# A change to a kernel

A Trainium2 kernel in Tile. Each change is traced through the code before it is run; then its result is given, and at the end why.

## The inputs

The reference program's inputs, by name, type and shape:

~~~text
L0_attn_x: float32 [8, 256, 256]
L0_attn_Wq: float32 [256, 256]
L0_attn_bq: float32 [256]
L0_attn_Wk: float32 [64, 256]
L0_attn_bk: float32 [64]
L0_attn_Wv: float32 [64, 256]
L0_attn_bv: float32 [64]
L0_attn_Wo: float32 [256, 256]
L0_attn_bo: float32 [256]
L0_attn_q_gain: float32 [16]
L0_ffn_router_w: float32 [8, 256]
L0_ffn_gate_w: float32 [8, 512, 256]
L0_ffn_up_w: float32 [8, 512, 256]
L0_ffn_down_w: float32 [8, 256, 512]
~~~

## The kernel

This version passes the check below.

~~~python
from contextlib import ExitStack
from itertools import chain
import concourse.bass as bass
import concourse.tile as tile
from concourse import mybir
from concourse.masks import make_identity
from concourse._compat import with_exitstack
F32 = mybir.dt.float32
F16 = mybir.dt.float16
F32R = mybir.dt.float32r
BF = mybir.dt.bfloat16
I32 = mybir.dt.int32
AF = mybir.ActivationFunctionType
ALU = mybir.AluOpType
AX = mybir.AxisListType
PS = bass.MemoryType.PSUM
B, S, D = 8, 256, 256
T = B * S
NT = T // 128
H, KVH, HD = 16, 4, 16
E, I = 8, 512
LN_EPS = 1e-5
RMS_EPS = 1.1920929e-07
TOP_P = 0.9
QKV = D + 2 * KVH * HD
def rsqrt(nc, pool, v, n, name):
    y = pool.tile([128, n], F32, name=name + "_y")
    t = pool.tile([128, n], F32, name=name + "_t")
    nc.vector.tensor_scalar(y.bitcast(I32), v.bitcast(I32), 1, None, ALU.logical_shift_right)
    nc.vector.tensor_scalar(
        y.bitcast(I32), y.bitcast(I32), -1.0, float(0x5F3759DF), ALU.mult, ALU.add
    )
    for _ in range(3):
        nc.vector.tensor_tensor(t, y, y, ALU.mult)
        nc.vector.scalar_tensor_tensor(t, t, -0.5, v, ALU.mult, ALU.mult)
        nc.vector.scalar_tensor_tensor(y, t, 1.5, y, ALU.add, ALU.mult)
    return y
G = 2
TG = T // G
NG = TG // 128
CAP = 432
NJ = (CAP + 127) // 128
NH4 = NJ * 4
XW = D + E
R1 = 2
HB = 6
GL = 3
TN = (4, 6)
@with_exitstack
def macaron_kernel(ctx: ExitStack, tc: tile.TileContext, x, wqkvT, bqkv, woT, bo, q_gain,
                   rwT, wpack, rope, tri, upper, iota, tokid, out):
    nc = tc.nc
    def matmul(*args, **kw):
        tc.keep_in_program_order(nc.tensor.matmul(*args, **kw))
    def transpose(*args, **kw):
        tc.keep_in_program_order(nc.tensor.transpose(*args, **kw))
    cp = ctx.enter_context(tc.tile_pool(name="const", bufs=1))
    dp = ctx.enter_context(tc.tile_pool(name="dram", bufs=1, space=bass.MemoryType.DRAM))
    pfm = ctx.enter_context(tc.tile_pool(name="pfm", bufs=2, space=PS))
    pgu = ctx.enter_context(tc.tile_pool(name="pgu", bufs=2, space=PS))
    pfr = ctx.enter_context(tc.tile_pool(name="pfr", bufs=2, space=PS))
    pbk = ctx.enter_context(tc.tile_pool(name="pbk", bufs=2, space=PS))
    rp = ctx.enter_context(tc.tile_pool(name="r_s", bufs=1))
    xrp = ctx.enter_context(tc.tile_pool(name="r_x", bufs=2))
    gp = ctx.enter_context(tc.tile_pool(name="f_g", bufs=2))
    hp = ctx.enter_context(tc.tile_pool(name="f_h", bufs=HB))
    thp = ctx.enter_context(tc.tile_pool(name="f_t", bufs=2))
    yp = ctx.enter_context(tc.tile_pool(name="f_y", bufs=4))
    wgp = ctx.enter_context(tc.tile_pool(name="w_g", bufs=4))
    wdp = ctx.enter_context(tc.tile_pool(name="w_d", bufs=5))
    x0 = ExitStack()
    xp = x0.enter_context(tc.tile_pool(name="x0", bufs=1))
    xin = [xp.tile([128, NG, D], F32, name=f"xin{g}") for g in range(G)]
    def load_x(g):
        for h in range(4):
            r0 = g * TG + h * 256
            (nc.scalar if g or h % 2 else nc.sync).dma_start(
                xin[g][:, 2 * h:2 * h + 2, :], x[r0:r0 + 256, :].rearrange("(t p) d -> p t d", p=128))
    load_x(0)
    rw_sb = cp.tile([128, 2, E], F32, name="rw_sb")
    nc.sync.dma_start(rw_sb, rwT.rearrange("(c p) e -> p c e", p=128))
    ident = cp.tile([128, 128], F32, name="ident")
    make_identity(nc, ident)
    identr = cp.tile([128, 128], F32R, name="identr")
    nc.gpsimd.tensor_copy(identr, ident)
    identb = cp.tile([128, 128], BF, name="identb")
    nc.gpsimd.tensor_copy(identb, ident)
    io = cp.tile([128, 32], F16, name="io")
    up_b = cp.tile([128, 128], BF, name="up_b")
    one_b = cp.tile([128, 128], BF, name="one_b")
    nc.gpsimd.memset(one_b, 1.0)
    tkid = cp.tile([128, NG], F32, name="tkid")
    msk = cp.tile([128, 128], BF, name="msk")
    w3h = cp.tile([128, 2, QKV], F32R, name="w3h")
    w3l = cp.tile([128, 2, QKV], F32R, name="w3l")
    woh = cp.tile([128, 2, D], F32R, name="woh")
    wol = cp.tile([128, 2, D], F32R, name="wol")
    bb = cp.tile([128, QKV], F32, name="bb")
    bob = cp.tile([128, D], F32, name="bob")
    gn = cp.tile([128, H], F32, name="gn")
    cs = cp.tile([128, 2, 2, HD], F32, name="cs")
    with tc.tile_pool(name="ld", bufs=1) as lp:
        iof = lp.tile([128, 32], F32, name="iof")
        nc.gpsimd.dma_start(iof, iota.to_broadcast([128, 32]))
        nc.gpsimd.tensor_copy(io, iof)
        upf = lp.tile([128, 128], F32, name="upf")
        nc.gpsimd.dma_start(upf, upper)
        nc.gpsimd.tensor_copy(up_b, upf)
        nc.gpsimd.dma_start(tkid, tokid)
    def attention_consts(lp):
        mf = lp.tile([128, 128], F32, name="mf")
        nc.scalar.dma_start(mf, tri)
        nc.vector.tensor_copy(msk, mf)
        w3 = lp.tile([128, 2, QKV], F32, name="w3")
        nc.scalar.dma_start(w3, wqkvT.rearrange("(c p) n -> p c n", p=128))
        wo = lp.tile([128, 2, D], F32, name="wo")
        nc.scalar.dma_start(wo, woT.rearrange("(c p) n -> p c n", p=128))
        nc.scalar.dma_start(bb, bqkv.to_broadcast([128, QKV]))
        nc.scalar.dma_start(bob, bo.to_broadcast([128, D]))
        nc.scalar.dma_start(gn, q_gain.to_broadcast([128, H]))
        nc.scalar.dma_start(cs, rope.rearrange("(t p) s d -> p t s d", p=128))
        nc.vector.tensor_scalar(gn, gn, HD ** -0.5, None, ALU.mult)
        for w, h_, l_ in ((w3, w3h, w3l), (wo, woh, wol)):
            nc.scalar.copy(h_, w)
            nc.vector.tensor_tensor(l_, w, h_.bitcast(F32), ALU.subtract)
    wsc_h = dp.tile([E, 128, 3072], F32, name="wsc_h")
    wsc_l = dp.tile([E, 128, 3072], F32, name="wsc_l")
    acc = [[dp.tile([TG, D], F32, name=f"acc{f}_{g}") for g in range(G)] for f in range(2)]
    xnd = [[dp.tile([TG, XW], F32, name=f"xnd{f}_{g}") for g in range(G)] for f in range(2)]
    cnts = cp.tile([128, 2 * G, E], F32, name="cnts")
    def layernorm(srcs, dsts, spread=False):
        n = len(srcs)
        mv = rp.tile([128, n, 2], F32, name="ln_mv", tag=f"ln_mv{n}", bufs=2)
        for i in range(n):
            st = rp.tile([128, 6], F32, name="ln_st", bufs=2)
            nc.vector.bn_stats(st, srcs[i])
            nc.vector.bn_aggr(mv[:, i, :], st)
        v = rp.tile([128, n], F32, name="ln_v", tag=f"ln_v{n}", bufs=2)
        nc.vector.tensor_scalar(v, mv[:, :, 1], LN_EPS, None, ALU.add)
        r = rsqrt(nc, rp, v, n, f"ln{n}")
        if spread:
            nb = rp.tile([128, n], F32, name="ln_nb", tag=f"ln_nb{n}", bufs=2)
            nc.vector.scalar_tensor_tensor(nb, mv[:, :, 0], -1.0, r, ALU.mult, ALU.mult)
        for i in range(n):
            if spread and i % 2:
                nc.scalar.activation(dsts[i], srcs[i], AF.Identity, bias=nb[:, i:i + 1],
                                     scale=r[:, i:i + 1])
            else:
                nc.vector.tensor_scalar(dsts[i], srcs[i], mv[:, i, 0:1], r[:, i:i + 1],
                                        ALU.subtract, ALU.mult)
    def bank():
        return pfr.tile([128, 512], F32, name="fr")
    def bbank(dt=F32):
        return pbk.tile([128, 512], dt, name="bk")
    def fbank():
        return pfm.tile([128, 512], F32, name="fm")
    def logits(xr, k, lgs, i, bank=bank):
        tp = bank()
        tpv = tp[:, :256].rearrange("p (c n) -> p c n", c=2)
        for c in range(2):
            transpose(tpv[:, c, :], xr[:, k, c * 128:(c + 1) * 128], ident)
        xf = rp.tile([128, 2, 128], F32, name="xf", bufs=2)
        nc.scalar.copy(xf, tpv)
        yield 0.22, 0.9
        lg = tp[:, 256:256 + E]
        for c in range(2):
            matmul(lg, xf[:, c, :], rw_sb[:, c, :], start=c == 0, stop=c == 1)
        nc.vector.tensor_copy(lgs[:, i, :], lg)
        yield 0.4, 0.3
    idxs = {}
    tanhs = []
    def rows_out(f, g, i, n, xr, eng=nc.sync):
        eng.dma_start(
            xnd[f][g][i * 128:(i + n) * 128, :D].rearrange("(t p) d -> p t d", p=128), xr)
    def top_p(lgs, n):
        mx = rp.tile([128, NG], F32, name="mx")[:, :n]
        nc.vector.tensor_reduce(mx, lgs, AX.X, ALU.max)
        p = rp.tile([128, NG, E], F32, name="p")[:, :n]
        nc.vector.tensor_tensor(p, lgs, mx.unsqueeze(2).to_broadcast([128, n, E]), ALU.subtract)
        nc.scalar.activation(p, p, AF.Exp)
        sm = rp.tile([128, NG], F32, name="sm")[:, :n]
        nc.vector.tensor_reduce(sm, p, AX.X, ALU.add)
        rs = rp.tile([128, NG], F32, name="rs")[:, :n]
        nc.vector.reciprocal(rs, sm)
        nc.vector.tensor_tensor(p, p, rs.unsqueeze(2).to_broadcast([128, n, E]), ALU.mult)
        bf = rp.tile([128, NG, E, E], F32, name="bf")[:, :n]
        for e in range(E):
            if e > 0:
                nc.vector.tensor_tensor(bf[:, :, e, :e], p[:, :, :e],
                                        p[:, :, e:e + 1].to_broadcast([128, n, e]), ALU.is_ge)
            nc.vector.tensor_tensor(bf[:, :, e, e:], p[:, :, e:],
                                    p[:, :, e:e + 1].to_broadcast([128, n, E - e]), ALU.is_gt)
        nc.vector.tensor_tensor(bf, bf, p.unsqueeze(2).to_broadcast([128, n, E, E]), ALU.mult)
        cum = rp.tile([128, NG, E], F32, name="cum")[:, :n]
        nc.vector.tensor_reduce(cum, bf, AX.X, ALU.add)
        m = rp.tile([128, NG, E], F32, name="m")[:, :n]
        nc.vector.tensor_scalar(m, cum, TOP_P, None, ALU.is_le)
        return p, m
    def dispatch(f, g, lgs, hots, oeng=nc.vector):
        n = NG
        p, m = top_p(lgs, n)
        wt = rp.tile([128, n, E], F32, name="wt")
        nc.vector.scalar_tensor_tensor(wt, m, 0.25, p, ALU.mult, ALU.mult)
        nc.sync.dma_start(xnd[f][g][:, D:].rearrange("(t p) d -> p t d", p=128), wt)
        mb = rp.tile([128, n, E], BF, name="mb")
        nc.vector.tensor_copy(mb, m)
        mc = rp.tile([128, n + 1, E], BF, name="mc")
        nc.vector.memset(mc[:, 0, :], 0.0)
        for i in range(n):
            nc.vector.tensor_tensor(mc[:, i + 1, :], mc[:, i, :], mb[:, i, :], ALU.add)
        yield 0, 8
        pk = bank()
        pos = pk[:, :n * E].rearrange("p (t e) -> p t e", e=E)
        matmul(pos, up_b, mb, start=True, stop=False)
        matmul(pos, one_b, mc[:, :n, :], start=False, stop=True)
        cn = pk[:, n * E:n * E + E]
        matmul(cn, one_b, mc[:, n, :], start=True, stop=True)
        yield 0.1, 8
        cnt = cnts[:, f * G + g, :]
        nc.vector.tensor_copy(cnt, cn)
        d = rp.tile([128, n, E], F32, name="d")
        nc.vector.tensor_tensor(d, tkid.unsqueeze(2).to_broadcast([128, n, E]), pos, ALU.subtract)
        nc.vector.tensor_tensor(d, d, cnt.unsqueeze(1).to_broadcast([128, n, E]), ALU.add)
        nc.vector.copy_predicated(d, m.bitcast(I32), pos)
        pi = rp.tile([128, n, E], I32, name="pi")
        nc.vector.tensor_scalar(pi, d, 1.0 / 32, -31.0 / 64, ALU.mult, ALU.add)
        lo = rp.tile([128, n, E], F16, name="lo")
        nc.vector.scalar_tensor_tensor(lo, pi, -32.0, d, ALU.mult, ALU.add)
        hi = rp.tile([128, n, E], F16, name="hi")
        nc.vector.tensor_copy(hi, pi)
        oh, hb = hots()
        for e0 in range(0, E, 4):
            es = slice(e0, e0 + 4)
            oeng.tensor_tensor(
                hb[:, :, es], hi[:, :, es].unsqueeze(3).to_broadcast([128, n, 4, NH4]),
                io[:, :NH4].unsqueeze(1).unsqueeze(1).to_broadcast([128, n, 4, NH4]), ALU.is_equal)
            nc.vector.tensor_tensor(
                oh[:, :, es], lo[:, :, es].unsqueeze(3).to_broadcast([128, n, 4, 32]),
                io.unsqueeze(1).unsqueeze(1).to_broadcast([128, n, 4, 32]), ALU.is_equal)
            nc.vector.tensor_tensor(
                hb[:, :, es], hb[:, :, es],
                tkid.unsqueeze(2).unsqueeze(3).to_broadcast([128, n, 4, NH4]), ALU.mult)
        ip = bank()
        for e in range(E):
            yield 0.22, 0
            for i in range(n):
                matmul(ip[:32, e * NH4:(e + 1) * NH4], oh[:, i, e, :], hb[:, i, e, :],
                                 start=i == 0, stop=i == n - 1)
        idx = rp.tile([128, E, NJ], I32, name="idx", bufs=2)
        ipv = ip[:32, :E * NH4].rearrange("p (e j q) -> p q e j", e=E, q=4)
        for q in range(4):
            nc.vector.tensor_copy(idx[q * 32:(q + 1) * 32], ipv[:, q])
        idxs[f, g] = idx
    def weights(e, o, n, pool, name, raw):
        wh = pool.tile([128, n], F32R, name=name + "h")
        wl = pool.tile([128, n], F32R, name=name + "l")
        if raw is not None:
            wr = raw.tile([128, n], F32, name="wr", tag=f"wr{n}")
            nc.sync.dma_start(wr, wpack[e, :, o:o + n])
            nc.scalar.copy(wh, wr)
            (nc.gpsimd if e == 0 else nc.vector).tensor_tensor(wl, wr, wh.bitcast(F32), ALU.subtract)
            nc.sync.dma_start(wsc_h[e, :, o:o + n], wh.bitcast(F32))
            nc.sync.dma_start(wsc_l[e, :, o:o + n], wl.bitcast(F32))
        else:
            nc.sync.dma_start(wh.bitcast(F32), wsc_h[e, :, o:o + n])
            nc.sync.dma_start(wl.bitcast(F32), wsc_l[e, :, o:o + n])
        return wh, wl
    def split_x(tpv, xh, xl):
        nc.scalar.copy(xh, tpv)
        nc.vector.tensor_tensor(xl, tpv, xh.bitcast(F32), ALU.subtract)
    def up(e, i, xh, xl, n, raw=None, solo=False):
        wh, wl = weights(e, i * 512, 512, wgp, "wg", raw)
        gu = []
        for o in range(2):
            ps = (bbank() if solo and o else pgu.tile([128, 512], F32, name="gu"))[:, :n]
            k = 0
            for c in range(2):
                sl = slice(o * 256 + c * 128, o * 256 + (c + 1) * 128)
                for w_, x_ in ((wh, xh), (wh, xl), (wl, xh)):
                    matmul(ps, w_[:, sl], x_[:, c, :n], start=k == 0, stop=k == 5)
                    k += 1
            gu.append(ps)
            if o == 0:
                th = thp.tile([128, CAP], F32, name="th")[:, :n]
                tanhs.append(nc.scalar.activation(th, ps, AF.Tanh, scale=0.5))
                nc.vector.scalar_tensor_tensor(th, th, 1.0, ps, ALU.add, ALU.mult)
                yield n * 0.0025, 0
        hf = thp.tile([128, CAP], F32, name="hf")[:, :n]
        nc.vector.tensor_tensor(hf, th, gu[1], ALU.mult)
        hh = hp.tile([128, CAP], F32R, name="hh")[:, :n]
        hl = hp.tile([128, CAP], F32R, name="hl")[:, :n]
        nc.scalar.copy(hh, hf)
        nc.vector.tensor_tensor(hl, hf, hh.bitcast(F32), ALU.subtract)
        yield n * 0.0025, 0
        return hh, hl
    def wdown(e, raw=None):
        return [weights(e, 2048 + i * 256, 256, wdp, "wd", raw) for i in range(4)]
    def down(yt, hs, wd, j, r):
        n = 0
        for i in range(4):
            hh, hl = hs[i]
            wh, wl = wd[i]
            for h_, w_ in ((hh, wh), (hh, wl), (hl, wh)):
                matmul(yt[:r], h_[:, j * 128:j * 128 + r], w_, start=n == 0, stop=n == 11)
                n += 1
    ffn_done = set()
    rows = [min(128, CAP - j * 128) for j in range(NJ)]
    def gather(f, g, e):
        xg = gp.tile([128, NJ, XW], F32, name="xg")
        for j, r in enumerate(rows):
            nc.gpsimd.indirect_dma_start(
                out=xg[:r, j, :], out_offset=None, in_=xnd[f][g],
                in_offset=bass.IndirectOffsetOnAxis(ap=idxs[f, g][:r, e, j:j + 1], axis=0))
        return xg
    def new_x():
        return (gp.tile([128, 2, CAP], F32R, name="xh"), gp.tile([128, 2, CAP], F32R, name="xl"),
                gp.tile([128, NJ], F32, name="we", bufs=3))
    def turn(e, xg, half, xh, xl, we):
        j0 = half * 2
        tpv = fbank().rearrange("p (c n) -> p c n", c=2)
        w = min(256, CAP - j0 * 128)
        for j in range(j0, min(j0 + 2, NJ)):
            r = rows[j]
            for c in range(2):
                transpose(tpv[:, c, (j - j0) * 128:(j - j0) * 128 + r],
                          xg[:r, j, c * 128:(c + 1) * 128], ident[:r, :r])
            nc.vector.tensor_copy(we[:r, j:j + 1], xg[:r, j, D + e:D + e + 1])
        cols = slice(j0 * 128, j0 * 128 + w)
        split_x(tpv[:, :, :w], xh[:, :, cols], xl[:, :, cols])
    def out_rows(f, g, e, we, hs, wd, scat):
        prev = list(scat)
        scat.clear()
        idx = idxs[f, g]
        for j, r in enumerate(rows):
            yt = fbank()
            down(yt[:, :D], hs, wd, j, r)
            ys = yp.tile([128, D], F32, name="ys")
            nc.scalar.activation(ys[:r], yt[:r, :D], AF.Copy, scale=we[:r, j:j + 1])
            ins = nc.gpsimd.indirect_dma_start(
                out=acc[f][g], out_offset=bass.IndirectOffsetOnAxis(ap=idx[:r, e, j:j + 1], axis=0),
                in_=ys[:r], in_offset=None, compute_op=ALU.add)
            for o in scat:
                tc.declare_no_dep(ins.ins, o.ins, reason="one expert's rows are distinct")
            for o in prev:
                tc.add_manual_dep(
                    ins.ins, o.ins.name,
                    mybir.DependencyInfo(mybir.DependencyClass.Sync, mybir.DependencyReason.DATA),
                    reason="the same rows may be added to by the expert before")
            scat.append(ins)
            if j == NJ - 1 and e == E - 1:
                ffn_done.add((f, g))
            yield 1.3, 0
    def ffn(*parts, raw=None, solo=lambda: True):
        todo = [(f, g, e) for f, g in parts for e in range(E)]
        scat = {p: [] for p in parts}
        outs, nxt = iter(()), None
        for k, (f, g, e) in enumerate(todo):
            if nxt is None:
                yield from outs
                while (f, g) not in idxs:
                    yield 0, None
                xg = gather(f, g, e)
                yield 0, GL
                nxt = new_x()
                for half in range(2):
                    turn(e, xg, half, *nxt)
                    yield 0.45, 0
                yield 0, 1.5
            xh, xl, we = nxt
            nxt = xg = None
            hs = []
            for i in range(4):
                if xg is None and i < 2 and k + 1 < len(todo) and todo[k + 1][:2] in idxs:
                    xg = gather(*todo[k + 1])
                for n, step in enumerate(steps(up(e, i, xh, xl, CAP, raw, solo()), hs), 2 * i):
                    yield step
                    if n >= 2:
                        c = next(outs, None)
                        if c is not None:
                            yield c
                    if xg is not None and n in TN:
                        if nxt is None:
                            nxt = new_x()
                        turn(todo[k + 1][2], xg, TN.index(n), *nxt)
                        yield 0.45, 0
            outs = out_rows(f, g, e, we, hs, wdown(e, raw), scat[f, g])
        yield 0, 2
        yield from outs
    def steps(gen, hs):
        while True:
            try:
                yield next(gen)
            except StopIteration as r:
                hs.append(r.value)
                return
    def ffn_dense(xa):
        xr = xrp.tile([128, 2, D], F32, name="xr")
        layernorm([xa[:, k, :] for k in range(2)], [xr[:, k, :] for k in range(2)])
        lgs = rp.tile([128, NG, E], F32, name="lgs", bufs=2)[:, :2]
        for k in range(2):
            yield from logits(xr, k, lgs, k)
        p, m = top_p(lgs, 2)
        wt = rp.tile([128, NG, E], F32, name="wt")[:, :2]
        nc.vector.scalar_tensor_tensor(wt, m, 0.25, p, ALU.mult, ALU.mult)
        xh = gp.tile([128, 2, CAP], F32R, name="xh")
        xl = gp.tile([128, 2, CAP], F32R, name="xl")
        tpv = fbank().rearrange("p (c n) -> p c n", c=2)
        for k in range(2):
            for c in range(2):
                transpose(tpv[:, c, k * 128:(k + 1) * 128],
                                    xr[:, k, c * 128:(c + 1) * 128], ident)
        split_x(tpv, xh[:, :, :256], xl[:, :, :256])
        for e in range(E):
            hs = []
            for i in range(4):
                hs.append((yield from up(e, i, xh, xl, 256)))
            wd = wdown(e)
            ps = fbank()
            for k in range(2):
                yt = ps[:, k * 256:(k + 1) * 256]
                down(yt, hs, wd, k, 128)
                nc.vector.scalar_tensor_tensor(xa[:, k, :], yt, wt[:, k, e:e + 1], xa[:, k, :],
                                               ALU.mult, ALU.add)
    def first_route(g, lead=False):
        lgs = rp.tile([128, NG, E], F32, name="lgs", bufs=2)
        xr = xp.tile([128, NG, D], F32, name="xr0")
        for i0 in range(0, NG, 4):
            sl = range(i0, i0 + 4)
            layernorm([xin[g][:, k, :] for k in sl], [xr[:, k, :] for k in sl], spread=lead)
            yield 0, 7
            parts = [logits(xr, k, lgs, k, bank=(bank, bbank)[k % 2] if lead else bank) for k in sl]
            yield from merge(*parts) if lead else chain(*parts)
            rows_out(0, g, i0, 4, xr[:, i0:i0 + 4, :], nc.scalar if lead else nc.sync)
        nc.sync.dma_start(acc[0][g].rearrange("(t p) d -> p t d", p=128), xin[g])
        yield from dispatch(0, g, lgs, lambda: (xp.tile([128, NG, E, 32], F16, name="oh"),
                                                xp.tile([128, NG, E, NH4], F16, name="hb")))
    def merge(*streams):
        live = list(streams)
        while live:
            for s_ in list(live):
                c = next(s_, None)
                if c is None:
                    live.remove(s_)
                else:
                    yield c
    def run(*streams):
        live = [[0.0, s_] for s_ in streams]
        now = 0.0
        while live:
            ready = [q for q in live if q[0] <= now]
            if not ready:
                now = min(q[0] for q in live)
                continue
            for q in ready:
                try:
                    c, lat = next(q[1])
                except StopIteration:
                    live.remove(q)
                    break
                if lat is not None:
                    now += c
                    q[0] = now + lat
                    break
            else:
                assert len(ready) < len(live), "every stream waits for another"
                now = min(q[0] for q in live if q[0] > now)
    def attention_setup():
        with tc.issue_after(tanhs[-1].ins), tc.tile_pool(name="ld2", bufs=1) as lp:
            attention_consts(lp)
        yield 0, 0
    def second_route():
        while not tanhs:
            yield 0, None
        with tc.issue_after(tanhs[0].ins):
            load_x(1)
        yield from first_route(1)
    def delayed(t, gen):
        yield 0, t
        yield from gen
    with tc.tile_pool(name="w_r", bufs=3) as wrp:
        run(first_route(0, lead=True))
        run(delayed(R1, second_route()), delayed(60, attention_setup()), ffn((0, 0), raw=wrp))
    x0.close()
    ap_ = ctx.enter_context(tc.tile_pool(name="a_s", bufs=1))
    bp = ctx.enter_context(tc.tile_pool(name="a_b", bufs=2))
    qs = [ap_.tile([128, H, 64], F32R, name=f"qs{i}") for i in range(2)]
    ks = [ap_.tile([128, KVH, 2, 64], F32R, name=f"ks{i}") for i in range(2)]
    vs = [ap_.tile([128, KVH, 32], F32, name=f"vs{i}") for i in range(6)]
    for q_ in qs:
        nc.gpsimd.memset(q_.bitcast(F32), 0.0)
    for k_ in ks:
        nc.gpsimd.memset(k_.bitcast(F32), 1.0)
    for v_ in vs:
        nc.gpsimd.memset(v_, 0.0)
        nc.gpsimd.memset(v_[:, :, 16:17], 1.0)
    NH = H + KVH
    PB = (6, 5)
    def att_load(b):
        g, bl = b // (NG // 2), b % (NG // 2)
        xa = bp.tile([128, 2, D], F32, name="xa", bufs=3)
        nc.sync.dma_start(xa, acc[0][g][bl * S:(bl + 1) * S, :].rearrange("(i p) d -> p i d", p=128))
        return xa
    def att_qkv(b, xa):
        sp = ap_
        vt = [vs[(2 * b + i) % 6] for i in range(2)]
        xn = sp.tile([128, 2, D], F32, name="xn", tag="ro")
        layernorm([xa[:, i, :] for i in range(2)], [xn[:, i, :] for i in range(2)])
        qkv = sp.tile([128, 2, QKV], F32, name="qkv")
        yield 0, 7
        for i in range(2):
            tp = bank()
            tpv = tp[:, :256].rearrange("p (c n) -> p c n", c=2)
            for c in range(2):
                transpose(tpv[:, c, :], xn[:, i, c * 128:(c + 1) * 128], ident)
            xh = sp.tile([128, 2, 128], F32R, name="axh", bufs=2)
            xl = sp.tile([128, 2, 128], F32R, name="axl", bufs=2)
            nc.scalar.copy(xh, tpv)
            nc.vector.tensor_tensor(xl, tpv, xh.bitcast(F32), ALU.subtract)
            yield 0.22, 1.6
            qp = bank()
            n = 0
            for c in range(2):
                for x_, w_ in ((xh, w3h), (xh, w3l), (xl, w3h)):
                    matmul(qp[:, :QKV], x_[:, c, :], w_[:, c, :], start=n == 0,
                                     stop=n == 5)
                    n += 1
            nc.vector.tensor_tensor(qkv[:, i, :], qp[:, :QKV], bb, ALU.add)
            nc.gpsimd.tensor_tensor(xa[:, i, :], xa[:, i, :], bob, ALU.add)
            yield 1.0, 0
        qk = qkv[:, :, :NH * HD].rearrange("p i (h d) -> p i h d", d=HD)
        rt = sp.tile([128, 2, NH, HD], F32, name="rt")
        nc.gpsimd.tensor_tensor(rt, qk, qk, ALU.mult)
        ss = sp.tile([128, 2 * NH], F32, name="ss")
        nc.vector.tensor_reduce(ss.rearrange("p (i h) -> p i h", i=2), rt, AX.X, ALU.add)
        nc.vector.tensor_scalar(ss, ss, 1.0 / HD, RMS_EPS, ALU.mult, ALU.add)
        rr = rsqrt(nc, sp, ss, 2 * NH, "rms").rearrange("p (i h) -> p i h", i=2)
        nc.vector.tensor_tensor(rr[:, :, :H], rr[:, :, :H],
                                gn.unsqueeze(1).to_broadcast([128, 2, H]), ALU.mult)
        nc.vector.tensor_tensor(qk, qk, rr.unsqueeze(3).to_broadcast([128, 2, NH, HD]), ALU.mult)
        ro = sp.tile([128, 2, NH, HD], F32, name="ro", tag="ro")
        for i in range(2):
            cb = cs[:, i, 0, :].unsqueeze(1).to_broadcast([128, NH, HD])
            nc.vector.tensor_tensor(ro[:, i], qk[:, i], cb, ALU.mult)
            for s_ in range(2):
                sb = cs[:, i, 1, s_ * 8:s_ * 8 + 8].unsqueeze(1).to_broadcast([128, NH, 8])
                nc.gpsimd.tensor_tensor(rt[:, i, :, s_ * 8:s_ * 8 + 8],
                                        qk[:, i, :, 8 - s_ * 8:16 - s_ * 8], sb, ALU.mult)
        nc.vector.tensor_tensor(ro, ro, rt, ALU.add)
        for i in range(2):
            q_, k_, v_ = qs[i], ks[i], vt[i]
            rq, rk = ro[:, i, :H, :], ro[:, i, H:, :]
            qd = q_[:, :, 0:32].rearrange("p h (r d) -> p h r d", r=2)
            nc.scalar.copy(qd, rq.unsqueeze(2).to_broadcast([128, H, 2, HD]))
            nc.vector.tensor_tensor(q_[:, :, 32:48], rq, q_[:, :, 0:16].bitcast(F32), ALU.subtract)
            for j in range(2):
                nc.scalar.copy(k_[:, :, j, 0:16], rk)
                nc.gpsimd.tensor_tensor(k_[:, :, j, 16:32], rk, k_[:, :, j, 0:16].bitcast(F32),
                                        ALU.subtract)
                nc.scalar.copy(k_[:, :, j, 32:48], rk)
            vv = qkv[:, i, NH * HD:].rearrange("p (h d) -> p h d", d=HD)
            nc.scalar.copy(v_[:, :, 0:16], vv)
        yield 0, 12
    def att_turn(b, res):
        qT = bp.tile([128, 8, S], F32R, name="qT")
        kT = bp.tile([128, KVH, S], F32R, name="kT")
        vt = [vs[(2 * b + i) % 6] for i in range(2)]
        for i in range(2):
            q_, k_ = qs[i], ks[i]
            tok = slice(i * 128, (i + 1) * 128)
            for g2 in range(2):
                tq = pfr.tile([128, 512], F32R, name="fr")
                tqv = tq.rearrange("p (a n) -> p a n", a=4)
                for a in range(4):
                    pr = g2 * 4 + a
                    transpose(
                        tqv[:, a, :], q_[:, 2 * pr:2 * pr + 2, :].rearrange("p j d -> p (j d)"), identr)
                nc.scalar.copy(qT[:, g2 * 4:g2 * 4 + 4, tok], tqv.bitcast(F32))
                yield 0.22, 0.4
            tk = pfr.tile([128, 512], F32R, name="fr")
            tkv = tk.rearrange("p (a n) -> p a n", a=4)
            for a in range(KVH):
                transpose(tkv[:, a, :], k_[:, a, :, :].rearrange("p j d -> p (j d)"), identr)
            nc.scalar.copy(kT[:, :, tok], tkv.bitcast(F32))
            yield 0.22, 0.4
        res.extend([qT, kT, vt])
    def att_max(qT, kT):
        sp = ap_
        nm = sp.tile([128, 2, 2, 2, 8], F32R, name="nm")
        for i in range(2):
            mxt = sp.tile([128, 2, 8], F32, name="mxt", bufs=2)
            for g2 in range(KVH):
                pb = [bank().rearrange("p (a n) -> p a n", a=2) for j in range(2)]
                for a in range(2):
                    for j in range(2):
                        rows = slice(j * 64, j * 64 + 48)
                        matmul(pb[j][:, a, :], qT[rows, g2 * 2 + a, i * 128:(i + 1) * 128],
                                         kT[rows, g2, :], start=True, stop=False)
                    for j in range(2):
                        matmul(pb[j][:, a, i * 128:(i + 1) * 128], identb, msk,
                                         start=False, stop=True)
                for j in range(2):
                    nc.vector.tensor_reduce(mxt[:, j, g2 * 2:g2 * 2 + 2],
                                            pb[j][:, :, :(i + 1) * 128], AX.X, ALU.max)
                yield 0.65, 1.3
            nc.vector.tensor_scalar(nm[:, i, :, 0, :], mxt, -1.0, None, ALU.mult)
            nc.vector.scalar_tensor_tensor(nm[:, i, :, 1, :], mxt, -1.0,
                                           nm[:, i, :, 0, :].bitcast(F32), ALU.mult, ALU.subtract)
            yield 0, 0.6
            tm = pfr.tile([128, 512], F32R, name="fr")
            transpose(tm[:32, :128], nm[:, i].rearrange("p j l a -> p (j l a)"), identr)
            nmT = sp.tile([32, 128], F32R, name="nmT", bufs=2)
            nc.vector.tensor_copy(nmT, tm[:32, :128].bitcast(F32))
            for j in range(2):
                nc.sync.dma_start(qT[j * 64 + 48:j * 64 + 50, :, i * 128:(i + 1) * 128].bitcast(F32),
                                  nmT[j * 16:(j + 1) * 16, :].bitcast(F32))
            yield 0.06, 0
        yield 0, 4
    def att_scores(qT, kT, g2, ps):
        for kt in range(2):
            nq = S - kt * 128
            p_ = ap_.tile([128, 2, 2, nq], F32, name=f"p{kt}", bufs=PB[kt])
            for j in range(2):
                pb = bbank().rearrange("p (a n) -> p a n", a=2)[:, :, :nq]
                rows = slice(j * 64, j * 64 + 50)
                matmul(pb, kT[rows, g2, kt * 128:(kt + 1) * 128],
                                 qT[rows, 2 * g2:2 * g2 + 2, kt * 128:], start=True, stop=True)
                nc.scalar.activation(p_[:, j], pb, AF.Exp)
            dg = p_[:, :, :, :128].rearrange("p j a n -> p (j a) n")
            nc.gpsimd.affine_select(out=dg, in_=dg, pattern=[[0, 4], [1, 128]],
                                    compare_op=ALU.is_ge, fill=0.0, base=0,
                                    channel_multiplier=-1)
            ps[kt].append(p_)
            yield 0.43 - 0.21 * kt, 1.2
    def att_values(vt, i, ps, at):
        ot = bbank()
        for kt in range(i + 1):
            q0 = (i - kt) * 128
            for g2 in range(KVH):
                matmul(ot[g2 * 32:(g2 + 1) * 32], vt[kt][:, g2, :],
                                 ps[kt][g2][:, :, :, q0:q0 + 128], start=kt == 0, stop=kt == i)
        oT = ap_.tile([128, 4, 128], F32, name="oT", bufs=2)
        nc.scalar.copy(oT.rearrange("p h n -> p (h n)"), ot)
        yield 0.95 * (i + 1), 1.2
        ov = bbank().rearrange("p (h n) -> p h n", h=4)
        for a in range(2):
            for j in range(2):
                transpose(ov[:, 2 * a + j, :], oT[:, 2 * j + a, :], ident)
        ov = ov.rearrange("p h (g d) -> p h g d", d=32)
        rc = ap_.tile([128, 4, KVH], F32, name="rc", bufs=2)
        nc.vector.reciprocal(rc, ov[:, :, :, HD])
        nc.vector.tensor_tensor(at.rearrange("p (g h) d -> p h g d", g=KVH), ov[:, :, :, :HD],
                                rc.unsqueeze(3).to_broadcast([128, 4, KVH, HD]), ALU.mult)
        yield 0.45, 0
    def att_out(xa, at):
        sp = ap_
        for i in range(2):
            af = at[i].rearrange("p h d -> p (h d)")
            tp = bbank()
            tpv = tp[:, :256].rearrange("p (c n) -> p c n", c=2)
            for c in range(2):
                transpose(tpv[:, c, :], af[:, c * 128:(c + 1) * 128], ident)
            ah = sp.tile([128, 2, 128], F32R, name="axh", bufs=2)
            al = sp.tile([128, 2, 128], F32R, name="axl", bufs=2)
            nc.scalar.copy(ah, tpv)
            nc.vector.tensor_tensor(al, tpv, ah.bitcast(F32), ALU.subtract)
            yield 0.22, 1.5
            ow = bbank()
            n = 0
            for c in range(2):
                for a_, w_ in ((ah, woh), (ah, wol), (al, woh)):
                    matmul(ow[:, :D], a_[:, c, :], w_[:, c, :], start=n == 0, stop=n == 5)
                    n += 1
            nc.vector.tensor_tensor(xa[:, i, :], ow[:, :D], xa[:, i, :], ALU.add)
            yield 0.65, 0
    def att_next(b, xa, lgs):
        g, bl = b // (NG // 2), b % (NG // 2)
        nc.sync.dma_start(acc[1][g][bl * S:(bl + 1) * S, :].rearrange("(i p) d -> p i d", p=128), xa)
        xr = xrp.tile([128, 2, D], F32, name="xr")
        layernorm([xa[:, i, :] for i in range(2)], [xr[:, i, :] for i in range(2)])
        rows_out(1, g, 2 * bl, 2, xr)
        yield 0, 6
        for i in range(2):
            yield from logits(xr, i, lgs, 2 * bl + i)
    def att_front(b, res):
        yield from att_turn(b, res)
        yield from att_max(*res[:2])
    def att_back(xa, qT, kT, vt):
        at = [ap_.tile([128, H, HD], F32, name=f"at{i}") for i in range(2)]
        ps = [[], []]
        for g2 in range(KVH):
            yield from att_scores(qT, kT, g2, ps)
        for i in range(2):
            yield from att_values(vt, i, ps, at[i])
        yield from att_out(xa, at)
    def attend(g):
        lgs = rp.tile([128, NG, E], F32, name="lgs", bufs=2)
        bs = list(range(g * NG // 2, (g + 1) * NG // 2))
        def batch(b):
            while (0, g) not in ffn_done or b > 0 and (b - 1, 0) not in att_done:
                yield 0, None
            xa = att_load(b)
            yield 0, 3
            yield from att_qkv(b, xa)
            att_done.add((b, 0))
            while b > 0 and (b - 1, 1) not in att_done:
                yield 0, None
            st = []
            yield from att_front(b, st)
            att_done.add((b, 1))
            while b > 0 and (b - 1, 2) not in att_done:
                yield 0, None
            yield from att_back(xa, *st)
            yield from att_next(b, xa, lgs)
            att_done.add((b, 2))
            if b == bs[-1]:
                yield from dispatch(1, g, lgs, lambda: (
                    ap_.tile([128, NG, E, 32], F16, name="oh", tag="p0", bufs=PB[0]),
                    ap_.tile([128, NG, E, NH4], F16, name="hb", tag="p1", bufs=PB[1])))
        return [batch(b) for b in bs]
    att_done = set()
    def finish(g):
        nc.sync.dma_start(out[g * TG:(g + 1) * TG, :], acc[1][g])
    def finishes():
        for g in range(G):
            while (1, g) not in ffn_done:
                yield 0, None
            finish(g)
        yield 0, 0
    run(*attend(0), *attend(1), ffn((0, 1), (1, 0), (1, 1), solo=lambda: (B - 1, 2) in att_done), finishes())
    most = rp.tile([1, 1], F32, name="most")
    nc.vector.tensor_reduce(most, cnts[0:1].rearrange("p a e -> p (a e)"), AX.X, ALU.max)
    mosti = rp.tile([1, 1], I32, name="mosti")
    nc.vector.tensor_copy(mosti, most)
    over = nc.values_load(mosti, min_val=0, max_val=TG)
    with tc.If(over > CAP):
        with tc.For_i(0, T, S) as t0:
            rows = bass.ds(t0, S)
            xa = bp.tile([128, 2, D], F32, name="xa", bufs=3)
            nc.sync.dma_start(xa, x[rows, :].rearrange("(i p) d -> p i d", p=128))
            st = []
            for part in (ffn_dense(xa), att_qkv(0, xa), att_front(0, st)):
                run(part)
            run(att_back(xa, *st))
            run(ffn_dense(xa))
            nc.sync.dma_start(out[rows, :].rearrange("(i p) d -> p i d", p=128), xa)
_OUTS = [((T, D), "float32")]
def _arrays(inputs):
    import numpy as np
    g = {k[3:]: np.asarray(v) for k, v in inputs.items()}
    a = {}
    a["x"] = g["attn_x"].reshape(T, D)
    a["wqkvT"] = np.concatenate([g["attn_Wq"].T, g["attn_Wk"].T, g["attn_Wv"].T], axis=1)
    a["bqkv"] = np.concatenate([g["attn_bq"], g["attn_bk"], g["attn_bv"]])[None]
    a["woT"] = g["attn_Wo"].T
    a["bo"] = g["attn_bo"][None]
    a["q_gain"] = g["attn_q_gain"][None]
    a["rwT"] = g["ffn_router_w"].T
    gt = g["ffn_gate_w"].transpose(0, 2, 1).reshape(E, 2, 128, I).transpose(0, 2, 1, 3).reshape(E, 128, 2 * I)
    ut = g["ffn_up_w"].transpose(0, 2, 1).reshape(E, 2, 128, I).transpose(0, 2, 1, 3).reshape(E, 128, 2 * I)
    dt = g["ffn_down_w"].transpose(0, 2, 1).reshape(E, 4, 128, D).transpose(0, 2, 1, 3).reshape(E, 128, 4 * D)
    gu = np.stack([gt.reshape(E, 128, 2, 4, 128), ut.reshape(E, 128, 2, 4, 128)], axis=2)
    gu = gu.transpose(0, 1, 4, 2, 3, 5).reshape(E, 128, 4 * I)
    a["wpack"] = np.concatenate([gu, dt], axis=2)
    inv = (1.0 / np.float32(10000.0) ** (np.arange(0, HD, 2, dtype=np.float32) / np.float32(HD))).astype(np.float32)
    fr = np.outer(np.arange(S, dtype=np.float32), inv)
    c, s = np.cos(fr), np.sin(fr)
    a["rope"] = np.stack([np.concatenate([c, c], 1), np.concatenate([s, -s], 1)], 1).astype(np.float32)
    a["tri"] = np.where(np.tril(np.ones((128, 128), bool)), 0.0, -1e30).astype(np.float32)
    a["upper"] = np.triu(np.ones((128, 128), np.float32), 1)
    a["iota"] = np.arange(32, dtype=np.float32)[None]
    a["tokid"] = np.arange(TG, dtype=np.float32).reshape(NG, 128).T
    return {k: np.ascontiguousarray(v) for k, v in a.items()}
def kernel(**inputs):
    import numpy as _np
    import concourse.bacc as _bacc
    import concourse.tile as _tile
    from concourse import mybir as _mybir
    from concourse.bass_utils import run_bass_kernel_spmd as _run
    nc = _bacc.Bacc("TRN2", target_bir_lowering=False, num_devices=1)
    arrays, args = {}, []
    for name, a in _arrays(inputs).items():
        arrays[f"in_{name}_dram"] = a
        args.append(nc.dram_tensor(f"in_{name}_dram", a.shape, _mybir.dt.from_np(a.dtype), kind="ExternalInput").ap())
    for i, (shape, dtype) in enumerate(_OUTS):
        dt = _mybir.dt.from_np(_np.dtype(dtype))
        args.append(nc.dram_tensor(f"out_{i}_dram", shape, dt, kind="ExternalOutput").ap())
    with _tile.TileContext(nc) as tc:
        macaron_kernel(tc, *args)
    r = _run(nc, [arrays], core_ids=[0])
    return r.results[0]["out_0_dram"].reshape(B, S, D)
~~~

## The check

Each version is built for the chip and then run in the instruction-level simulator with its race detector on. The run must end, and the outputs must be finite and agree with the reference within bounds. A version can fail by a data race, a semaphore race, a deadlock, NaN or inf, wrong values, a read of memory that it has not written, or a refusal by the build. The simulator fills memory that was never written with NaN and refuses most reads of bytes that still belong to an earlier tile. Tile gives a tile its slot at its first write; tiles of one tag take their slots in the order in which the code first writes them, while other ready work may be reordered; a deadlock over slots is found when the kernel is built.

## Change 1, to the kernel above

~~~diff
--- before.py
+++ after.py
@@ -45,6 +45,8 @@
 R1 = 2
 HB = 6
 GL = 3
+FM, FR = 1, 3
+LT, LX, LS = 0.3, 0.6, 0.5
 TN = (4, 6)
 @with_exitstack
 def macaron_kernel(ctx: ExitStack, tc: tile.TileContext, x, wqkvT, bqkv, woT, bo, q_gain,
@@ -56,9 +58,9 @@
         tc.keep_in_program_order(nc.tensor.transpose(*args, **kw))
     cp = ctx.enter_context(tc.tile_pool(name="const", bufs=1))
     dp = ctx.enter_context(tc.tile_pool(name="dram", bufs=1, space=bass.MemoryType.DRAM))
-    pfm = ctx.enter_context(tc.tile_pool(name="pfm", bufs=2, space=PS))
+    pfm = ctx.enter_context(tc.tile_pool(name="pfm", bufs=FM, space=PS))
     pgu = ctx.enter_context(tc.tile_pool(name="pgu", bufs=2, space=PS))
-    pfr = ctx.enter_context(tc.tile_pool(name="pfr", bufs=2, space=PS))
+    pfr = ctx.enter_context(tc.tile_pool(name="pfr", bufs=FR, space=PS))
     pbk = ctx.enter_context(tc.tile_pool(name="pbk", bufs=2, space=PS))
     rp = ctx.enter_context(tc.tile_pool(name="r_s", bufs=1))
     xrp = ctx.enter_context(tc.tile_pool(name="r_x", bufs=2))
@@ -575,13 +577,13 @@
                     transpose(
                         tqv[:, a, :], q_[:, 2 * pr:2 * pr + 2, :].rearrange("p j d -> p (j d)"), identr)
                 nc.scalar.copy(qT[:, g2 * 4:g2 * 4 + 4, tok], tqv.bitcast(F32))
-                yield 0.22, 0.4
+                yield 0.22, LT
             tk = pfr.tile([128, 512], F32R, name="fr")
             tkv = tk.rearrange("p (a n) -> p a n", a=4)
             for a in range(KVH):
                 transpose(tkv[:, a, :], k_[:, a, :, :].rearrange("p j d -> p (j d)"), identr)
             nc.scalar.copy(kT[:, :, tok], tkv.bitcast(F32))
-            yield 0.22, 0.4
+            yield 0.22, LT
         res.extend([qT, kT, vt])
     def att_max(qT, kT):
         sp = ap_
@@ -589,19 +591,16 @@
         for i in range(2):
             mxt = sp.tile([128, 2, 8], F32, name="mxt", bufs=2)
             for g2 in range(KVH):
-                pb = [bank().rearrange("p (a n) -> p a n", a=2) for j in range(2)]
-                for a in range(2):
-                    for j in range(2):
-                        rows = slice(j * 64, j * 64 + 48)
-                        matmul(pb[j][:, a, :], qT[rows, g2 * 2 + a, i * 128:(i + 1) * 128],
-                                         kT[rows, g2, :], start=True, stop=False)
-                    for j in range(2):
-                        matmul(pb[j][:, a, i * 128:(i + 1) * 128], identb, msk,
-                                         start=False, stop=True)
                 for j in range(2):
+                    pb = bank().rearrange("p (a n) -> p a n", a=2)
+                    rows = slice(j * 64, j * 64 + 48)
+                    for a in range(2):
+                        matmul(pb[:, a, :], qT[rows, g2 * 2 + a, i * 128:(i + 1) * 128],
+                               kT[rows, g2, :], start=True, stop=False)
+                        matmul(pb[:, a, i * 128:(i + 1) * 128], identb, msk, start=False, stop=True)
                     nc.vector.tensor_reduce(mxt[:, j, g2 * 2:g2 * 2 + 2],
-                                            pb[j][:, :, :(i + 1) * 128], AX.X, ALU.max)
-                yield 0.65, 1.3
+                                            pb[:, :, :(i + 1) * 128], AX.X, ALU.max)
+                    yield 0.33, LX
             nc.vector.tensor_scalar(nm[:, i, :, 0, :], mxt, -1.0, None, ALU.mult)
             nc.vector.scalar_tensor_tensor(nm[:, i, :, 1, :], mxt, -1.0,
                                            nm[:, i, :, 0, :].bitcast(F32), ALU.mult, ALU.subtract)
@@ -625,12 +624,14 @@
                 matmul(pb, kT[rows, g2, kt * 128:(kt + 1) * 128],
                                  qT[rows, 2 * g2:2 * g2 + 2, kt * 128:], start=True, stop=True)
                 nc.scalar.activation(p_[:, j], pb, AF.Exp)
+                if j == 0:
+                    yield 0.22 - 0.11 * kt, LS
             dg = p_[:, :, :, :128].rearrange("p j a n -> p (j a) n")
             nc.gpsimd.affine_select(out=dg, in_=dg, pattern=[[0, 4], [1, 128]],
                                     compare_op=ALU.is_ge, fill=0.0, base=0,
                                     channel_multiplier=-1)
             ps[kt].append(p_)
-            yield 0.43 - 0.21 * kt, 1.2
+            yield 0.22 - 0.11 * kt, LS
     def att_values(vt, i, ps, at):
         ot = bbank()
         for kt in range(i + 1):
@@ -696,7 +697,8 @@
         lgs = rp.tile([128, NG, E], F32, name="lgs", bufs=2)
         bs = list(range(g * NG // 2, (g + 1) * NG // 2))
         def batch(b):
-            while (0, g) not in ffn_done or b > 0 and (b - 1, 0) not in att_done:
+            while ((0, g) not in ffn_done or b > 0 and (b - 1, 0) not in att_done
+                   or b > 2 and (b - 3, 2) not in att_done):
                 yield 0, None
             xa = att_load(b)
             yield 0, 3
~~~

### Trace

1. The hunks in order.
 - New constants `FM, FR = 1, 3` and `LT, LX, LS = 0.3, 0.6, 0.5`.
 - `pfm` goes from 2 to 1 buffer and `pfr` from 2 to 3 (PSUM tags `fm` and `fr`).
 - `att_turn` lag falls from 0.4 to 0.3.
 - `att_max` uses one `fr` bank per `j` instead of a pair, with a yield after each.
 - `att_scores` gains a yield after `j == 0`, with `p_` (tags `p0`, `p1`) half written.
 - `batch` waits additionally for `(b - 3, 2)`.

2. PSUM space. Each pool tile is 128 x 512 x 4 bytes, 2 KiB per partition, one bank. The total is 1 + 2 + 3 + 2 = 8 banks, exactly the eight that the Trainium skill's PSUM page gives. The SBUF pools keep their sizes.

3. Can one `fm` bank deadlock? That needs a tile whose last reader is emitted after the next `fbank()`'s first write.
 - In `turn`, transposes fill `tpv`, and `split_x` reads it before any yield.
 - In `out_rows`, `down(yt[:, :D], ...)` is followed by `nc.scalar.activation(ys[:r], yt[:r, :D], ...)` before `yield 1.3, 0`.
 - In `ffn_dense`, `tpv` is read by `split_x` before the first `ps = fbank()`. Each `ps` is consumed in the `k` loop of its own expert.

 No two `fm` tiles overlap in code order. The readers on ScalarE and VectorE need nothing from a later matmul, so this costs time only.

4. Which `fr` tiles live across a yield? They are `tp` in `logits`, `pk` in `dispatch`, and `ip` in `dispatch` across eight yields. The `lead` merge takes two `bank()` and two `bbank()` tiles, which fits 3 and 2. In the attention run, `att_next` sits between the `(b - 1, 2)` gate and `att_done.add((b, 2))`, so one `logits` is open at a time, plus possibly the dispatch of batch 3. That is two held and one left for transient tiles. `att_max` formerly needed two at once and now needs one, completed before its yield. The pressure drops.

5. Is accumulation in the new `att_max` right? For one `pb` and a=0, the 256-column matmul has `start=True`, then `msk` is added on `i*128:(i+1)*128` with `start=False`. For a=1, start clears the bank's bits. By the PSUM page, data remains when bits are cleared, and a=0 has no more additions. Its 256 columns therefore stay whole, and a=1's mask finds its bits set. The reduce reads `[:, :, :(i + 1) * 128]`, all written. At i=1, j=1, g2=3 it fills `mxt[:, 1, 6:8]`. All 16 entries are filled before `nm` is formed.

6. Row tiles in one bank. A query-key matmul for j=1 uses SBUF rows 64 to 111, and the mask uses all 128 rows. The two share row groups, unlike two disjoint row tiles. Each `pb` now sees only one `j`, and the other `j` has its own tile. A bank passes from one to the other only after the VectorE reduce has read it. That wait closes the collision question between row tiles 0 and 64.

7. `att_scores` with the extra yield. For j=0, `pb` is consumed by `Exp` into `p_[:, 0]` before yielding, so no `bk` tile stays open. `affine_select` still follows both exps in code, and `ps[kt].append(p_)` still follows it. Could another stream take too many `p0` or `p1` slots meanwhile? Only `dispatch` shares the tags. Four scores tiles plus one `oh` is 5 of 6, and four plus one `hb` is 5 of 5. Backs are serialised by `(b - 1, 2)`, so the previous four tiles have had their last reader emitted.

8. The new gate. `b > 2` gives b=3 waiting for `(0, 2)`, b=4 for `(1, 2)`, and b=7 for `(4, 2)`. Each key is added by `att_done.add((b, 2))` of a lower batch, so there is no circle. The FFN stream waits for `idxs[1, 0]`, which batch 3 supplies without needing it. For b=3, `vs[(2 * b + i) % 6]` is `vs[0]` and `vs[1]`, the tiles of batch 0, and `xa` has three buffers. The gate puts both reuses after the readers in code.

9. Can changed lags make `att_qkv(b)` overwrite `qs` and `ks` before `att_turn(b - 1)` is emitted? The gate `(b - 1, 0)` does not exclude it; only the simulated clock in `run` does. Setting batch 0's `(0, 0)` to t=0:
 - FFN steps cost about 1.1 and fill each lag. `att_max` steps now take about 0.33 + 1.15, sixteen times, near 24. The old eight took 0.65 + 2.2, near 23.
 - With `att_turn` near 8 and about 9 for the tails and for batch 1's steps, front 0 ends near 41.
 - Batch 1's qkv takes 3 + 7 + about 7.5 + 12 plus rounding, near 31. Batch 2 then needs about 19 more, so its write of `qs` is near 50 or 51.
 - Batch 1's six turns run from 41 to about 48.6, ahead of it. List order also serves batch 1 before batch 2.

 The margin is small, but it has changed by only about one unit from the old lags.

10. Later batches. Back 0 takes about 49, so `(0, 2)` is near 90 and batch 3 writes `qs` near 109. The turns of batch 2 end near 92. Batch 4 waits for `(1, 2)` near 139 and writes near 158, while front 2 ended near 127. The new gate widens this margin.

11. `qT` and `kT` have two buffers. Does front(b) come before the last reader, `att_scores(b - 2)`? Front 2 starts near 84, and scores 0 end near 65. Front 3 starts near 127, and scores 1 end near 114. Front 4 is at least 28 after `(1, 2)`, near 170, with scores 2 near 163. All are in order, though by estimate rather than by an explicit flag.

12. Other shared tiles. `axh` and `axl` with two buffers have at most one open set from `att_qkv` and one from `att_out`. `nm` is written only within fronts, which are serialised by `(b - 1, 1)`. `at` belongs to serialised backs. In the fallback, `run(att_back(xa, *st))` handles the added yields like any others.

13. Weighing. Space, accumulation, bank lifetimes and gates all close. The riskiest access is batch 2's write of `qs` against batch 1's turns. It is held by `yield 0, 12` and the load lags rather than by a dependency, and the estimate keeps it in order. A slip there would give wrong values, and a slip on `qT` a slot deadlock. The forecast is a pass.

Verdict before the run: it passes the check (chance of passing: 82 in 100).

### Result

The version passed the check.

## Why change 1 passed

A near version deadlocked:

~~~text
DeadlockException: Deadlock detected!
Tile mc_9992 (needed by I-9993, InstMemset from kernel.py::210) is waiting for a slot of tag 'mc' (without tag= or offset=, a tile's tag is its name) of pool 'r_s' (bufs=1); all of that tag's slots are held by mc_6828.
Tile xa_4585 (needed by I-4586, InstDMACopy from kernel.py::503) is waiting for a slot of tag 'xa' (without tag= or offset=, a tile's tag is its name) of pool 'a_b' (bufs=3); all of that tag's slots are held by xa_2859, xa_3357, xa_3953.
[cut]
~~~

From that version to this one:

~~~diff
--- before.py
+++ after.py
@@ -698,5 +698,6 @@
         bs = list(range(g * NG // 2, (g + 1) * NG // 2))
         def batch(b):
-            while (0, g) not in ffn_done or b > 0 and (b - 1, 0) not in att_done:
+            while ((0, g) not in ffn_done or b > 0 and (b - 1, 0) not in att_done
+                   or b > 2 and (b - 3, 2) not in att_done):
                 yield 0, None
             xa = att_load(b)
~~~

`xa` has `bufs=3`, and a batch uses its tile from `att_load` through `att_next`. Batch 3's load therefore needs batch 0's slot. The added term `b > 2 and (b - 3, 2) not in att_done` lets that load be emitted only after `att_done.add((b, 2))` of batch 0, so every reader of the old tile precedes it in code. The same holds for batches 4 to 7.

The near version lacks only this term. Its gate `(b - 1, 0)` covers just the end of the previous `att_qkv`. Its message shows `xa_4585`, written by an `InstDMACopy`, waiting while `xa_2859`, `xa_3357` and `xa_3953` hold all three slots: a fourth load came before a holder was finished.

Likely the cycle closes because matmuls and transposes pass through `keep_in_program_order`. The fourth batch's transposes, which need its load, stand ahead of matmuls that the first still has to run before it can free its tile. The printed part of the message names no such edge. The wait of `mc_9992` on `mc_6828` is likely downstream.

The kernel before the change also lacks the term. Its pass likely rests on the pacing of `run`; the changed yields move that pacing.

On a chip. No chip run of this version is shown, and a pass in the simulator leaves that open.

The trace in hindsight. Step 8 decided it: the new gate puts the reuse of three `xa` buffers after the readers in code. Step 13 ranked the `qs` write as riskiest, while the near version's run shows that without the gate the slot of `xa` is the fragile place; by the trace's own times batch 3 could load near 62 without the gate, before `(0, 2)` near 90.

Step 4 is false in "`ip` in `dispatch` across eight yields": the first of the eight comes before the first matmul, so the bank is held across seven. Its conclusion stands.

Steps 9 to 11 rest on estimated clock times. The pass settles that no such slip occurred on this schedule; it confirms none of the figures.

To carry over. When a change alters the yields or lags of interleaved streams, count for each rotating tag how many tiles can be open at once, and look for a gate that holds the first write of tile n + `bufs` behind the last reader of tile n in code order.
